# A change to a kernel

A Trainium2 kernel in Tile. Each change is traced through the code before it is run; then its result is given, and at the end why.

## The inputs

From the reference program:

~~~python
kernel_name = 'mk_flamingo_gated_d1_seqx_r4_244abd'
def setup_inputs(seed: int=0):
    np.random.seed(seed)
    _w = jnp.asarray
    def _rec_inputs():
        import jax
        import jax.numpy as jnp
        _rk = jax.random.key(seed)
        x = -0.000125 + 0.9999 * jax.random.normal(jax.random.fold_in(_rk, 1), (4, 512, 512), jnp.float32)
        _lenS = 512 - jax.random.randint(jax.random.fold_in(_rk, 7), (4,), 0, max(1, 512 // 4) + 1, jnp.int32)
        _lenS2 = 512 - jax.random.randint(jax.random.fold_in(_rk, 8), (4,), 0, max(1, 512 // 4) + 1, jnp.int32)
        itok_BxS_13_99985 = jax.random.randint(jax.random.fold_in(_rk, 11), (4, 512), 13, 99986, jnp.int32)
        _ctx_2048P = jax.random.normal(jax.random.fold_in(_rk, 12), (4, 16, 512), jnp.float32)
        _ctx_2048c = jax.random.dirichlet(jax.random.fold_in(_rk, 512), 0.3 * jnp.ones((16,), jnp.float32), (4, 512))
        _ctx_2048t = jnp.einsum('bsk,bkd->bsd', _ctx_2048c, _ctx_2048P)
        _ctx_2048t = _ctx_2048t * jax.lax.rsqrt(jnp.mean(jnp.square(_ctx_2048t)) + 1e-12) * 0.953939
        ctx_2048 = 6.82029e-06 + 0.0200006 * (_ctx_2048t + 0.3 * jax.random.normal(jax.random.fold_in(_rk, 612), (4, 512, 512), jnp.float32))
        _g = jax.random.normal(jax.random.fold_in(_rk, 9001), (2, 1), jnp.float32)
        _g = jnp.sign(_g) * jnp.maximum(jnp.abs(_g), 1.0) + (_g == 0) * 1.0
        g_xattn = _g[0]
        g_ffn = _g[1]
        return (x, itok_BxS_13_99985, ctx_2048, g_xattn, g_ffn)
    x, itok_BxS_13_99985, ctx_2048, g_xattn, g_ffn = _rec_inputs()
    def _L0_xattn_setup():
        import jax, jax.numpy as jnp
        import numpy as np
        B, S, D = (4, 1024, 512)
        E = 4
        F = 2048 // E
        VOCAB = 25000
        key = jax.random.key(seed)
        k1, k2, k3, k4, k5 = jax.random.split(key, 5)
        hidden_states = jax.random.normal(k1, (B, S, D), dtype=jnp.float32)
        token_ids = jax.random.randint(k2, (B, S), 0, VOCAB, dtype=jnp.int64)
        Wg = jax.random.normal(k3, (E, F, D), dtype=jnp.float32) * 0.02
        Wu = jax.random.normal(k4, (E, F, D), dtype=jnp.float32) * 0.02
        Wd = jax.random.normal(k5, (E, D, F), dtype=jnp.float32) * 0.02
        return {'hidden_states': hidden_states, 'token_ids': token_ids, 'Wg': Wg, 'Wu': Wu, 'Wd': Wd}
    _L0_xattn_all = _L0_xattn_setup()
    _L0_xattn_in = {k: v for k, v in _L0_xattn_all.items() if k in ()}
    del _L0_xattn_all
    def _L0_ffn_setup():
        import jax, jax.numpy as jnp
        import numpy as np
        TOP_K = 2
        key = jax.random.key(seed)
        ks = jax.random.split(key, 5)
        B, S, D, INTER, E = (4, 512, 512, 512, 8)
        x = jax.random.normal(ks[0], (B, S, D), dtype=jnp.float32)
        w1 = jax.random.normal(ks[1], (INTER, D), dtype=jnp.float32) * (1.0 / np.sqrt(D))
        w3 = jax.random.normal(ks[2], (INTER, INTER), dtype=jnp.float32) * (1.0 / np.sqrt(INTER))
        w2 = jax.random.normal(ks[3], (D, INTER), dtype=jnp.float32) * (1.0 / np.sqrt(INTER))
        wr = jax.random.normal(ks[4], (E, D), dtype=jnp.float32) * (1.0 / np.sqrt(D))
        return {'x': x, 'w1': w1, 'w3': w3, 'w2': w2, 'wr': wr}
    _L0_ffn_all = _L0_ffn_setup()
    _L0_ffn_in = {k: v for k, v in _L0_ffn_all.items() if k in ('w1', 'w3', 'w2', 'wr')}
    del _L0_ffn_all
    return {'x': x, 'itok_BxS_13_99985': itok_BxS_13_99985, 'ctx_2048': ctx_2048, 'g_xattn': g_xattn, 'g_ffn': g_ffn, 'L0_ffn_w1': _L0_ffn_in['w1'], 'L0_ffn_w3': _L0_ffn_in['w3'], 'L0_ffn_w2': _L0_ffn_in['w2'], 'L0_ffn_wr': _L0_ffn_in['wr']}
~~~

## The kernel

This version passes the check below.

~~~python
from contextlib import ExitStack
import concourse.bass as bass
import concourse.tile as tile
from concourse import mybir
from concourse.masks import make_identity
from concourse._compat import with_exitstack
F32 = mybir.dt.float32
BF16 = mybir.dt.bfloat16
F16 = mybir.dt.float16
I32 = mybir.dt.int32
I16 = mybir.dt.int16
AF = mybir.ActivationFunctionType
ALU = mybir.AluOpType
AX = mybir.AxisListType
SP = mybir.EngineType.SP
ACT = mybir.EngineType.Activation
P = 128
EPS = 1e-5
BOUNDS = (6250.0, 12500.0, 18750.0)
@with_exitstack
def tile_gated_moe_ffn(
    ctx: ExitStack,
    tc: tile.TileContext,
    x: bass.AP,
    ids: bass.AP,
    ctxT: bass.AP,
    g_xattn: bass.AP,
    g_ffn: bass.AP,
    w1T: bass.AP,
    w3T: bass.AP,
    w2T: bass.AP,
    wrT: bass.AP,
    out: bass.AP,
):
    nc = tc.nc
    NT, D = x.shape
    E = ctxT.shape[0] // D
    NR = 8
    Q = wrT.shape[1]
    KC = D // P
    NJ = NT // P
    NP = NJ + 1
    NF = NJ - (E - 1)
    NC = 2 * ((NT - E * (2 * P - 1) + 2 * P - 1) // (2 * P))
    G = P // Q
    assert E == 4 and G == 4
    TB = 1024
    NB = NT // TB
    HB = TB // 2
    TT = HB // P
    assert NB == 2 and KC == 4
    const = ctx.enter_context(tc.tile_pool(name="const", bufs=1))
    MP = 6
    mp = ctx.enter_context(tc.tile_pool(name="mp", bufs=MP))
    xp = ctx.enter_context(tc.tile_pool(name="xp", bufs=6))
    work = ctx.enter_context(tc.tile_pool(name="work", bufs=3))
    small = ctx.enter_context(tc.tile_pool(name="small", bufs=4))
    ps_mm = ctx.enter_context(tc.tile_pool(name="ps_mm", bufs=2, space=bass.MemoryType.PSUM))
    ps_x = ctx.enter_context(tc.tile_pool(name="ps_x", bufs=2, space=bass.MemoryType.PSUM))
    ps_y = ctx.enter_context(tc.tile_pool(name="ps_y", bufs=1, space=bass.MemoryType.PSUM))
    ps_tp = ctx.enter_context(tc.tile_pool(name="ps_tp", bufs=2, space=bass.MemoryType.PSUM))
    ps_acc = ctx.enter_context(tc.tile_pool(name="ps_acc", bufs=1, space=bass.MemoryType.PSUM))
    positions = ExitStack()
    pos = positions.enter_context(tc.tile_pool(name="pos", bufs=1))
    on_the_way = {
        "lane", "atlane0", "atlane1", "atlane2", "passes", "what", "place", "over", "rank_in", "incl",
        "keep", "cum", "hot", "before", "later", "stepped", "behind", "ones", "place0", "number",
        "idt", "pad", "what0", "psum", "padded", "lanes", "inpass",
    }
    def ct_(shape, dtype, name):
        if name in on_the_way:
            return pos.tile(list(shape), dtype, tag=name, name=name)
        return const.tile(list(shape), dtype, tag=name, name=name)
    idt = ct_([P, NJ], I32, "idt")
    nc.sync.dma_start(idt, ids)
    gates = ct_([P, 2], F32, "gates")
    def load_w(src, name):
        w = ct_([P, KC, src.shape[1]], F32, name)
        nc.sync.dma_start(w, src.rearrange("(k p) f -> p k f", p=P))
        return w
    cum = ct_([P, E + 1, NJ], BF16, "cum")
    nc.vector.memset(cum[:, 0, :], 1.0)
    nc.vector.memset(cum[:, E, :], 0.0)
    ones = ct_([P, P], BF16, "ones")
    nc.vector.memset(ones, 1.0)
    keep = ct_([P, E, NJ], F32, "keep")
    nc.vector.memset(keep, 1.0)
    nc.vector.memset(keep[:, :, 0:1], 0.0)
    ones_f = ct_([P, 3 * E], F32, "ones_f")
    nc.vector.memset(ones_f, 1.0)
    extra = ct_([P, 3, E], F32, "extra")
    nc.vector.memset(extra[:, 0:2, :], 0.0)
    nc.vector.memset(extra[:, 2, :], float(Q - 1))
    whole = ct_([P, 3, E], I32, "whole")
    nc.vector.memset(whole[:, 0, :], -2 * P)
    nc.vector.memset(whole[:, 1, :], -P)
    nc.vector.memset(whole[:, 2, :], -Q)
    size = ct_([P, 4, E], I32, "size")
    nc.vector.memset(size[:, 0, :], 0)
    cut = ct_([P, 3 * E + 1], F32, "cut")
    nc.vector.memset(cut, 0.0)
    bounds = ct_([P, E - 1], F32, "bounds")
    for e in range(1, E):
        nc.vector.memset(bounds[:, e - 1 : e], BOUNDS[e - 1])
    NX = 3 * E - 1
    steps = ct_([P, NX], F32, "steps")
    nc.vector.memset(steps, float(D))
    for e in (E, 2 * E):
        nc.vector.memset(steps[:, e - 1 : e], float(-(E - 1) * D))
    before = ct_([P, P], BF16, "before")
    nc.gpsimd.memset(before, -1.0)
    nc.gpsimd.affine_select(
        out=before, in_=before, pattern=[[-1, P]], compare_op=ALU.is_ge,
        fill=0.0, base=0, channel_multiplier=1,
    )
    H = 6
    lane = ct_([P, P, H], I16, "lane")
    nc.gpsimd.iota(lane, pattern=[[1, P], [0, H]], base=0, channel_multiplier=0)
    passes = ct_([P, NP, NJ], I16, "passes")
    nc.gpsimd.iota(passes, pattern=[[P, NP], [0, NJ]], base=0, channel_multiplier=0)
    number = ct_([P, NJ], F16, "number")
    nc.gpsimd.iota(
        number, pattern=[[1, NJ]], base=1, channel_multiplier=NJ,
        allow_small_or_imprecise_dtypes=True,
    )
    NU = NF + (NP - NF) * G
    place0 = ct_([P, NU], F32, "place0")
    nc.gpsimd.iota(
        place0[:, 0:NF], pattern=[[P, NF]], base=0, channel_multiplier=0,
        allow_small_or_imprecise_dtypes=True,
    )
    nc.gpsimd.iota(
        place0[:, NF:NU], pattern=[[Q, NU - NF]], base=NF * P, channel_multiplier=0,
        allow_small_or_imprecise_dtypes=True,
    )
    ident = ct_([P, P], F32, "ident")
    make_identity(nc, ident)
    rank = ct_([P, TT, NR], F32, "rank")
    for e in range(NR):
        nc.gpsimd.memset(rank[:, :, e : e + 1], float(NR - e))
    tg = ct_([P, 2], F32, "tg")
    nc.scalar.activation(tg, ones_f[:, 0:2], AF.Silu)
    nc.vector.tensor_tensor(
        cum[:, 1:E, :],
        idt.unsqueeze(1).to_broadcast([P, E - 1, NJ]),
        bounds.unsqueeze(2).to_broadcast([P, E - 1, NJ]),
        ALU.is_ge,
    )
    hot = ct_([P, E, NJ], BF16, "hot")
    nc.vector.tensor_sub(hot, cum[:, 0:E, :], cum[:, 1 : E + 1, :])
    cnt = ps_mm.tile([P, 2, E, NJ], F32, tag="mm", name="cnt")
    nc.tensor.matmul(cnt[:, 0], ones, hot, start=True, stop=True)
    nc.tensor.matmul(cnt[:, 1], before, hot, start=True, stop=True)
    idle = ps_mm.tile([P, D], F32, tag="mm", name="idle")
    def busy(n):
        for _ in range(n):
            nc.tensor.matmul(idle, ones, ones.unsqueeze(1).to_broadcast([P, D // P, P]), start=True, stop=True)
    busy(10)
    incl = ct_([P, E, NJ], F32, "incl")
    nc.vector.tensor_tensor_scan(
        incl.rearrange("p e j -> p (e j)"),
        keep.rearrange("p e j -> p (e j)"),
        cnt[:, 0].rearrange("p e j -> p (e j)"),
        0.0, ALU.mult, ALU.add,
    )
    num = ct_([P, 3, E], I32, "num")
    nc.vector.tensor_tensor(
        num, incl[:, :, NJ - 1].unsqueeze(1).to_broadcast([P, 3, E]), extra, ALU.add
    )
    nc.vector.tensor_tensor(size[:, 1:4, :], num, whole, ALU.bitwise_and)
    alone = ct_([P, 3, E], I32, "alone")
    nc.vector.tensor_sub(alone, size[:, 1:4, :], size[:, 0:3, :])
    def wide(a):
        return a.unsqueeze(2).to_broadcast([P, E, NJ])
    rank_in = ct_([P, E, NJ], F32, "rank_in")
    nc.vector.tensor_add(rank_in, incl, cnt[:, 1])
    nc.vector.tensor_tensor_scan(
        cut[:, 1 : 3 * E + 1], ones_f, alone.rearrange("p h e -> p (h e)"), 0.0, ALU.mult, ALU.add
    )
    over = ct_([P, 2, E, NJ], F32, "over")
    nc.vector.tensor_tensor(
        over,
        rank_in.unsqueeze(1).to_broadcast([P, 2, E, NJ]),
        size[:, 1:3, :].unsqueeze(3).to_broadcast([P, 2, E, NJ]),
        ALU.is_ge,
    )
    jump = ct_([P, 2, E], F32, "jump")
    nc.vector.tensor_sub(
        jump.rearrange("p h e -> p (h e)"), cut[:, E : 3 * E], cut[:, 1 : 2 * E + 1]
    )
    place = ct_([P, E, NJ], F32, "place")
    nc.vector.tensor_tensor(place, rank_in, wide(cut[:, 0:E]), ALU.add)
    nc.vector.tensor_tensor(
        over, over, jump.unsqueeze(3).to_broadcast([P, 2, E, NJ]), ALU.mult
    )
    start = ct_([P, NX], F32, "start")
    nc.vector.scalar_tensor_tensor(start, cut[:, 1 : 3 * E], 0.0, steps, ALU.is_le, ALU.mult)
    nc.vector.tensor_add(place, place, over[:, 0])
    which0 = ct_([P, 1], I32, "which0")
    with nc.allow_low_precision("whole numbers below 4096"):
        nc.vector.tensor_reduce(which0, start, AX.X, ALU.add)
    nc.vector.tensor_add(place, place, over[:, 1])
    nc.vector.tensor_mul(place, place, hot)
    padded = ct_([P, NJ], I16, "padded")
    with nc.allow_low_precision("whole numbers below 4096"):
        nc.vector.tensor_reduce(padded, place.rearrange("p e j -> p j e"), AX.X, ALU.add)
    lanes = ct_([P, NJ], I16, "lanes")
    nc.vector.tensor_single_scalar(lanes, padded, P - 1, op=ALU.bitwise_and)
    inpass = ct_([P, NJ], I16, "inpass")
    nc.vector.tensor_single_scalar(inpass, padded, -P, op=ALU.bitwise_and)
    what0 = ct_([P, NJ], F16, "what0")
    nc.vector.scalar_tensor_tensor(what0, inpass, 0.0, number, ALU.is_equal, ALU.mult)
    at_lane = []
    for i, j in enumerate(range(0, NJ, H)):
        n = min(H, NJ - j)
        at = ct_([P, P, n], F16, f"atlane{i}")
        nc.vector.tensor_tensor(
            at,
            lane[:, :, 0:n],
            lanes[:, j : j + n].unsqueeze(1).to_broadcast([P, P, n]),
            ALU.is_equal,
        )
        at_lane.extend(at[:, :, k] for k in range(n))
    tok0 = ps_x.tile([P, 1], F32, tag="x", name="tok0")
    for j in range(NJ):
        nc.tensor.matmul(
            tok0, at_lane[j], what0[:, j : j + 1], start=(j == 0), stop=(j == NJ - 1)
        )
    busy(3)
    from_row0 = ct_([P, 1], I32, "from_row0")
    nc.vector.tensor_scalar(from_row0, tok0, -1.0, 0.0, ALU.add, ALU.max)
    what = ct_([P, NP, NJ], F16, "what")
    nc.vector.tensor_tensor(
        what, passes, inpass.unsqueeze(1).to_broadcast([P, NP, NJ]), ALU.is_equal
    )
    nc.vector.tensor_tensor(
        what, what, number.unsqueeze(1).to_broadcast([P, NP, NJ]), ALU.mult
    )
    tok = ps_x.tile([P, NP], F32, tag="x", name="tok")
    for j in range(NJ):
        nc.tensor.matmul(
            tok, at_lane[j], what[:, :, j], start=(j == 0), stop=(j == NJ - 1)
        )
    which = ct_([P, NU], I32, "which")
    later = ct_([P, 3 * E, NU], F32, "later")
    stepped = ct_([P, NX, NU], F32, "stepped")
    busy(10)
    from_row = ct_([P, NP], I32, "from_row")
    nc.vector.tensor_scalar(from_row, tok, -1.0, 0.0, ALU.add, ALU.max)
    nc.vector.tensor_tensor(
        later,
        place0.unsqueeze(1).to_broadcast([P, 3 * E, NU]),
        cut[:, 1 : 3 * E + 1].unsqueeze(2).to_broadcast([P, 3 * E, NU]),
        ALU.is_ge,
    )
    nc.vector.tensor_tensor(
        stepped,
        later[:, 0:NX],
        steps.unsqueeze(2).to_broadcast([P, NX, NU]),
        ALU.mult,
    )
    with nc.allow_low_precision("whole numbers below 4096"):
        nc.vector.tensor_reduce(which, stepped.rearrange("p e n -> p n e"), AX.X, ALU.add)
    first = ct_([P, NU - NF], I32, "first")
    to_row = ct_([P, NP], I32, "to_row")
    def row_tables():
        pad = ct_([P, NP], F32, "pad")
        nc.vector.tensor_scalar(pad, tok, 1.0, float(4 * NT), ALU.is_lt, ALU.mult)
        nc.vector.scalar_tensor_tensor(to_row, tok, -1.0, pad, ALU.add, ALU.add)
        pads = ct_([P, E], F32, "pads")
        nc.vector.tensor_sub(pads, size[:, 3, :], num[:, 0, :])
        behind = ct_([P, E, NU - NF], F32, "behind")
        nc.vector.tensor_tensor(
            behind,
            later[:, 2 * E : 3 * E, NF:NU],
            pads.unsqueeze(2).to_broadcast([P, E, NU - NF]),
            ALU.mult,
        )
        psum = ct_([P, NU - NF], F32, "psum")
        nc.vector.tensor_reduce(psum, behind.rearrange("p e n -> p n e"), AX.X, ALU.add)
        nc.vector.tensor_sub(psum, place0[:, NF:NU], psum)
        nc.vector.tensor_scalar(
            first, psum, float(-(NB - 1) * TB), float(TB), ALU.add, ALU.min
        )
    hT2 = [ct_([P, KC, TB + (Q if b == NB - 1 else 0)], F32, f"hT2_{b}") for b in range(NB)]
    s1 = ct_([P, KC, TB], F32, "s1")
    acc = ps_acc.tile([P, D], F32, tag="acc", name="acc")
    accT = ps_acc.tile([P, KC, NR], F32, tag="acc", name="accT")
    aT = ct_([P, KC, Q], F32, "aT")
    nc.gpsimd.memset(aT, 0.0)
    x_first = ct_([P, P], F32, "x_first")
    nc.gpsimd.memset(x_first, 0.0)
    def moments(xt, mv, name):
        st = small.tile([P, 6], F32, tag="st", name=f"st_{name}")
        nc.vector.bn_stats(st, xt)
        nc.vector.bn_aggr(mv, st)
    def inverse_roots(var, name):
        n = var.shape[1]
        v, r, q, w, rs = (
            small.tile([P, n], F32, tag=f"{t}{n}", name=f"{t}_{name}") for t in ("v", "r", "q", "w", "rs")
        )
        def square():
            if n == 1:
                nc.vector.scalar_tensor_tensor(q, r, v, r, ALU.mult, ALU.mult)
            else:
                nc.vector.tensor_mul(q, r, r)
                nc.vector.tensor_mul(q, q, v)
        nc.vector.tensor_scalar_add(v, var, EPS)
        nc.vector.tensor_scalar(
            r.bitcast(I32), v.bitcast(I32), -0.5, float(0x5F3759DF), ALU.mult, ALU.add
        )
        square()
        nc.vector.tensor_scalar(w, q, 0.375, -1.25, ALU.mult, ALU.add)
        nc.vector.tensor_mul(w, w, q)
        nc.vector.scalar_tensor_tensor(r, w, 1.875, r, ALU.add, ALU.mult)
        square()
        nc.vector.tensor_scalar(q, q, -0.5, 1.5, ALU.mult, ALU.add)
        nc.vector.tensor_mul(rs, r, q)
        return rs
    def transposed(h, name):
        tp = ps_tp.tile([P, KC * P], F32, tag="tp", name=f"tp_{name}")
        for k in range(KC):
            nc.tensor.transpose(tp[:, k * P : (k + 1) * P], h[:, k * P : (k + 1) * P], ident)
        return tp
    order = [0, 1, 2, 3, NF, 4, 5, 6, 7, NF + 1, 8, 9, NF + 2, 10, 11, NF + 3, 12]
    assert sorted(order) == list(range(NP))
    xs, x1s, mvs, rss, hs, hTs, gTs, gs, hs2, mats = {}, {}, {}, {}, {}, {}, {}, {}, {}, {}
    pairs = {}
    late = order[0:3]
    def gather(p):
        xt = xp.tile([P, D], F32, tag="x", name=f"x_{p}")
        nc.gpsimd.indirect_dma_start(
            out=xt,
            out_offset=None,
            in_=x,
            in_offset=bass.IndirectOffsetOnAxis(
                ap=from_row0
                if p == order[0]
                else (from_row if p in order[1:3] else rows_on)[:, p : p + 1],
                axis=0,
            ),
        )
        xs[p] = xt
    def pair_of(p):
        return small.tile([P, 2, 2], F32, tag="mvs", name=f"mvs_{p}")
    def normed(p, xt, mv, rs, name):
        h = work.tile([P, D], F32, tag="h", bufs=3, name=f"h_{name}{p}")
        if rs is None:
            nc.vector.tensor_scalar(h, xt, mv[:, 0:1], None, ALU.subtract)
        else:
            nc.vector.tensor_scalar(h, xt, mv[:, 0:1], rs, ALU.subtract, ALU.mult)
        return h
    def centre(p):
        hs[p] = normed(p, xs[p], mvs.pop(p), None if p in late else rss.pop(p), "a")
    def turn_in(p):
        tp = transposed(hs.pop(p), f"a{p}")
        hTs[p] = work.tile([P, KC * P], F32, tag="hT", bufs=2, name=f"hT_{p}")
        nc.scalar.copy(hTs[p], tp)
    def first_in(p):
        n = D // 2
        raw = work.tile([P, KC * P], F32, tag="h", bufs=3, name=f"raw_{p}")
        for i in range(2):
            tp = ps_tp.tile([P, n], F32, tag="tp", name=f"tp_a{p}_{i}")
            for k in range(n // P):
                c = i * n + k * P
                nc.tensor.transpose(tp[:, k * P : (k + 1) * P], xs[p][:, c : c + P], ident)
            nc.scalar.copy(raw[:, i * n : (i + 1) * n], tp)
        total = small.tile([P, 1], F32, tag="total", name="total")
        nc.vector.tensor_reduce(total, xs[p], AX.X, ALU.add)
        spread = ps_y.tile([P, P], F32, tag="y", name="spread")
        nc.tensor.matmul(spread, total.to_broadcast([P, P]), ident, start=True, stop=True)
        hTs[p] = work.tile([P, KC * P], F32, tag="hT", bufs=2, name=f"hT_{p}")
        for i in range(2):
            half = slice(i * n, (i + 1) * n)
            nc.vector.scalar_tensor_tensor(
                hTs[p][:, half].rearrange("p (k t) -> p k t", t=P),
                spread.unsqueeze(1).to_broadcast([P, n // P, P]),
                -1.0 / D,
                raw[:, half].rearrange("p (k t) -> p k t", t=P),
                ALU.mult,
                ALU.add,
            )
    units = []
    for p in order:
        if p >= NF:
            units.extend(((p,), NF + (p - NF) * G + i) for i in range(G))
        elif p >= NC:
            units.append(((p,), p))
        elif p % 2 == 0:
            units.append(((p, p + 1), p))
    loaded = []
    def load(n):
        for ps, i in units[len(loaded) : len(loaded) + n]:
            at = nc.values_load(
                look_up(i),
                engines=[SP],
                min_val=0,
                max_val=(E - 1) * D,
                skip_runtime_bounds_check_because="an expert's number, times D",
            )
            m = mp.tile([P, KC, D], F32, tag="m", name=f"m_{i}")
            nc.sync.dma_start(m, ctxT[bass.ds(at, D), :].rearrange("(k p) f -> p k f", p=P))
            for p in ps:
                mats.setdefault(p, []).append(m)
            loaded.append(i)
    def load_free(i):
        n = len(loaded)
        while n < len(units) and (
            n < MP or max(order.index(p) for p in units[n - MP][0]) < i
        ):
            n += 1
        load(n - len(loaded))
    def expert_product(out_ps, lhs, p, inside=None):
        n = P // len(mats[p])
        for k in range(KC):
            if k == KC - 1 and inside is not None:
                inside()
            for i, m in enumerate(mats[p]):
                nc.tensor.matmul(
                    out_ps[i * n : (i + 1) * n, :],
                    lhs[:, k * P + i * n : k * P + (i + 1) * n],
                    m[:, k, :],
                    start=(k == 0),
                    stop=(k == KC - 1),
                )
    def up(p, inside=None):
        z = ps_mm.tile([P, D], F32, tag="mm", name=f"z_{p}")
        hT = hTs.pop(p)
        turned = p < NF and p not in late
        if turned:
            for c in range(KC):
                for k in range(KC):
                    nc.tensor.matmul(
                        z[:, c * P : (c + 1) * P],
                        mats[p][0][:, k, c * P : (c + 1) * P],
                        hT[:, k * P : (k + 1) * P],
                        start=(k == 0),
                        stop=(k == KC - 1),
                    )
        else:
            expert_product(z, hT, p, inside)
        g = work.tile(
            [P, D], F32, tag="gT" if turned else "g", bufs=2 if turned else 1, name=f"g_{p}"
        )
        if p in late:
            rs = rss.pop(p)
            nc.scalar.activation(g, z, AF.Silu, scale=rs)
            nc.vector.scalar_tensor_tensor(g, z, rs, g, ALU.mult, ALU.mult)
        else:
            nc.scalar.activation(g, z, AF.Silu)
            nc.vector.tensor_mul(g, z, g)
        (gTs if turned else gs)[p] = g
    def turn_mid(p):
        if p not in gs:
            return
        tp = transposed(gs.pop(p), f"g{p}")
        gT = work.tile([P, KC * P], F32, tag="gT", bufs=2, name=f"gT_{p}")
        nc.scalar.copy(gT, tp)
        gTs[p] = gT
    def down(p):
        y = ps_mm.tile([P, D], F32, tag="mm", name=f"y_{p}")
        expert_product(y, gTs.pop(p), p)
        mats.pop(p)
        xt = xs.pop(p)
        nc.vector.scalar_tensor_tensor(xt, y, tg[:, 0:1], xt, ALU.mult, ALU.add)
        nc.gpsimd.indirect_dma_start(
            out=out,
            out_offset=bass.IndirectOffsetOnAxis(ap=to_row[:, p : p + 1], axis=0),
            in_=xt,
            in_offset=None,
            bounds_check=NT - 1,
            oob_is_err=False,
        )
        x1s[p] = xt
    def norms(p_in, p_out):
        xt = x1s.pop(p_out)
        mv = mvs[p_in] if p_in is not None else pair_of(p_out)[:, 1]
        both = pairs.pop(p_in) if p_in is not None else None
        if both is None:
            moments(xt, mv, f"f{p_out}")
            rs = inverse_roots(mv[:, 1:2], f"f{p_out}")
            hs2[p_out] = normed(p_out, xt, mv, rs, "f")
            return
        moments(xt, both[:, 0], f"f{p_out}")
        rs = inverse_roots(both[:, :, 1], f"f{p_out}")
        hs2[p_out] = normed(p_out, xt, both[:, 0], rs[:, 0:1], "f")
        rss[p_in] = rs[:, 1:2]
    def look_at(p):
        pairs[p] = pair_of(p)
        mvs[p] = pairs[p][:, 1]
        moments(xs[p], mvs[p], f"a{p}")
    def turn_out(p):
        tp = transposed(hs2.pop(p), f"f{p}").rearrange("p (k t) -> p k t", k=KC)
        if p < NF:
            b, t = divmod(p, TB // P)
            nc.scalar.copy(hT2[b][:, :, t * P : (t + 1) * P], tp)
            return
        for i in range(G):
            n = (p - NF) * G + i
            place = NF * P + n * Q - (NB - 1) * TB
            at = nc.values_load(
                first[0:1, n : n + 1],
                engines=[ACT],
                min_val=min(place - E * (Q - 1), TB),
                max_val=min(place, TB),
                skip_runtime_bounds_check_because="its place less at most E (Q - 1) pads, at most TB",
            )
            nc.scalar.copy(hT2[NB - 1][:, :, bass.ds(at, Q)], tp[:, :, i * Q : (i + 1) * Q])
    def route(b, lt):
        def st(name, shape=(P, TT, NR)):
            return small.tile(list(shape), F32, tag=name, name=f"{name}_{b}")
        def wide(a):
            return a.unsqueeze(2).to_broadcast([P, TT, NR])
        def first_max(src, i):
            mx = st(f"mx{i}", (P, TT))
            nc.vector.tensor_reduce(mx, src, AX.X, ALU.max)
            oh = st(f"oh{i}")
            nc.vector.tensor_tensor(oh, src, wide(mx), ALU.is_equal)
            nc.vector.tensor_mul(oh, oh, rank)
            rk = st(f"rk{i}", (P, TT))
            nc.vector.tensor_reduce(rk, oh, AX.X, ALU.max)
            nc.vector.tensor_tensor(oh, oh, wide(rk), ALU.is_equal)
            return mx, oh
        l1 = lt[:, :, 0:NR]
        m1, oh1 = first_max(l1, 1)
        l2 = st("l2")
        nc.vector.scalar_tensor_tensor(l2, oh1, -1e30, l1, ALU.mult, ALU.add)
        m2, oh2 = first_max(l2, 2)
        d = st("d", (P, TT))
        nc.vector.tensor_sub(d, m1, m2)
        yield
        half = st("half", (P, TT))
        nc.scalar.activation(half, d, AF.Tanh, scale=0.5)
        yield
        p1 = st("p1", (P, TT))
        nc.vector.tensor_scalar(p1, half, 0.5, 0.5, ALU.mult, ALU.add)
        p2 = st("p2", (P, TT))
        nc.vector.tensor_scalar(p2, half, -0.5, 0.5, ALU.mult, ALU.add)
        g = small.tile([P, TT, Q], F32, tag="g", bufs=4, name=f"g_{b}")
        nc.gpsimd.memset(g, 0.0)
        nc.vector.tensor_tensor(oh1, oh1, wide(p1), ALU.mult)
        nc.vector.tensor_tensor(oh2, oh2, wide(p2), ALU.mult)
        nc.vector.tensor_add(g[:, :, 0:NR], oh1, oh2)
        return g
    def sums_of_w1():
        h = D // 2
        a11, a12 = w1[:, 0:2, 0:h], w1[:, 2:4, 0:h]
        a21, a22 = w1[:, 0:2, h:D], w1[:, 2:4, h:D]
        ss = [ffp.tile([P, 2, h], F32, tag=f"S{i}", name=f"S{i}") for i in (1, 2, 4)]
        ss.insert(2, a21)
        w1_sums.extend((a11, a12, a22, ss))
        nc.vector.tensor_add(ss[0], a21, a22)
        yield
        nc.vector.tensor_sub(ss[1], ss[0], a11)
        yield
        nc.vector.tensor_sub(ss[2], a11, a21)
        yield
        nc.vector.tensor_sub(ss[3], a12, ss[1])
        yield
    def sums_of_w3():
        h = D // 2
        b11, b12 = w3[:, 0:2, 0:h], w3[:, 0:2, h:D]
        b21, b22 = w3[:, 2:4, 0:h], w3[:, 2:4, h:D]
        ts = [ffp.tile([P, 2, h], F32, tag=f"V{i}", name=f"V{i}") for i in range(1, 5)]
        w3_sums.extend((b11, b21, b22, ts))
        nc.vector.tensor_sub(ts[0], b12, b11)
        yield
        nc.vector.tensor_sub(ts[1], b22, ts[0])
        yield
        nc.vector.tensor_sub(ts[2], b22, b12)
        yield
        nc.vector.tensor_sub(ts[3], b21, ts[1])
        yield
    def sums_of_hT(b):
        lgs = [logits(b, half) for half in range(2)]
        b11, b12 = hT2[b][:, 0:2, 0:HB], hT2[b][:, 0:2, HB:TB]
        b21, b22 = hT2[b][:, 2:4, 0:HB], hT2[b][:, 2:4, HB:TB]
        ts = [ffp.tile([P, 2, HB], F32, tag=f"T{i}", name=f"T{i}_{b}") for i in (1, 2, 4)]
        ts.insert(2, b12)
        nc.vector.tensor_sub(ts[0], b12, b11)
        lts[b] = [turned(b, half, lg) for half, lg in enumerate(lgs)]
        nc.vector.tensor_sub(ts[1], b22, ts[0])
        nc.vector.tensor_sub(ts[2], b22, b12)
        nc.vector.tensor_sub(ts[3], b21, ts[1])
        return b11, b21, b22, ts
    def first_layer(b):
        a11, a12, a22, (sa1, sa2, sa3, sa4) = w1_sums
        b11, b21, b22, (t1, t2, t3, t4) = hT_sums[b]
        xs_, c1s, u2s, ys, c7s = {}, {}, {}, {}, {}
        late = []
        def product(out_ps, a, bb, c, start):
            for k in range(2):
                nc.tensor.matmul(
                    out_ps,
                    a[:, k, c * P : (c + 1) * P],
                    bb[:, k, :],
                    start=start and k == 0,
                    stop=k == 1,
                    skip_group_check=True,
                )
        def kept(ps, name, c):
            t = ffp.tile([P, HB], F32, tag=name, name=f"{name}_{b}_{c}")
            nc.scalar.copy(t, ps)
            return t
        def active(m, half, ps, other=None):
            to = s1[:, m, half * HB : (half + 1) * HB]
            if other is not None:
                nc.vector.tensor_add(to, ps, other)
                late.append(to)
            else:
                nc.scalar.activation(to, ps, AF.Silu)
        def catch_up():
            for to in late:
                nc.scalar.activation(to, to, AF.Silu)
            late.clear()
        def p1(c):
            xs_[c] = ps_x.tile([P, HB], F32, tag="x", name=f"X_{b}_{c}")
            product(xs_[c], a11, b11, c, True)
            c1s[c] = kept(xs_[c], "c1", c)
        def p2(c):
            z = ps_mm.tile([P, HB], F32, tag="mm", name=f"Z_{b}_{c}")
            product(z, a12, b21, c, True)
            active(c, 0, z, c1s.pop(c))
        def p6(c):
            product(xs_[c], sa2, t2, c, False)
            u2s[c] = kept(xs_[c], "u2", c)
        def p7(c):
            ys[c] = ps_y.tile([P, HB], F32, tag="y", name=f"Y_{b}_{c}")
            product(ys[c], sa3, t3, c, True)
            c7s[c] = kept(ys[c], "c7", c)
        def p5(c):
            product(xs_[c], sa1, t1, c, False)
            active(2 + c, 1, xs_[c], c7s.pop(c))
        def p4(c):
            product(ys[c], a22, t4, c, False)
            active(2 + c, 0, ys.pop(c), u2s.pop(c))
        def p3(c):
            product(xs_[c], sa4, b22, c, False)
            active(c, 1, xs_.pop(c))
        todo = [
            (p1, 0), (p2, 0), (p1, 1), (p2, 1), (p6, 0), (p7, 0), (p5, 0),
            (p4, 0), (p3, 0), (p6, 1), (p7, 1), (p5, 1), (p4, 1), (p3, 1),
        ]
        for i, (f, c) in enumerate(todo):
            f(c)
            if i % 2 == 1:
                yield
                catch_up()
    def logits(b, half):
        lg = ps_x.tile([P, P], F32, tag="x", name=f"lg_{b}_{half}")
        for k in range(KC):
            cols = hT2[b][:, k, half * HB : (half + 1) * HB].rearrange("p (t c) -> p t c", t=TT)
            for i in range(P // Q):
                nc.tensor.matmul(
                    lg[i * Q : (i + 1) * Q, :],
                    wr[:, k, :],
                    cols[:, :, i * Q : (i + 1) * Q],
                    start=(k == 0),
                    stop=(k == KC - 1),
                )
        return lg
    def turned(b, half, lg):
        lt = small.tile([P, TT, Q], F32, tag="lt", bufs=2, name=f"lt_{b}_{half}")
        nc.vector.transpose(lt.rearrange("p t q -> p (t q)"), lg)
        return lt
    def ffn(b):
        gs_ = []
        def routes():
            for half in range(2):
                gs_.append((yield from route(2 * b + half, lts[b][half])))
        looking = routes()
        for i, _ in enumerate(first_layer(b)):
            if i == 1:
                pay()
            if i > 1:
                next(looking, None)
            yield
        yield from coupled(b, 0, gs_)
        if b < NB - 1:
            yield from coupled(b, 2, gs_)
        else:
            yield from last_tiles(b, gs_)
    def gated(b, half, t, part=None):
        c0, n = (0, D) if part is None else (part * D // 2, D // 2)
        v = ps_mm.tile([P, n], F32, tag="mm", name=f"v_{b}_{half}_{t}_{c0}")
        for k in range(KC):
            nc.tensor.matmul(
                v,
                s1[:, k, half * HB + t * P : half * HB + (t + 1) * P],
                w3[:, k, c0 : c0 + n],
                start=(k == 0),
                stop=(k == KC - 1),
            )
        s2 = work.tile([P, n], F32, tag="s2", bufs=5, name=f"s2_{b}_{half}_{t}_{c0}")
        nc.scalar.activation(s2, v, AF.Silu)
        return s2
    def add(i, g, t, s2, start, stop):
        nc.tensor.matmul(
            acc[i * Q : (i + 1) * Q, :],
            g[:, t, :],
            s2,
            start=start,
            stop=stop,
            skip_group_check=True,
        )
    def pay():
        for a in owed:
            add(*a)
        owed.clear()
    def coupled(b, c0, gs_):
        n = D // 2
        b11, b21, b22, (t1, t2, t3, t4) = w3_sums
        cs = (c0, c0 + 1)
        a11s, a12s, a22s, sums = [], [], [], []
        for c in cs:
            lo, hi = slice(c * P, (c + 1) * P), slice(HB + c * P, HB + (c + 1) * P)
            a11, a12, a21, a22 = s1[:, 0:2, lo], s1[:, 2:4, lo], s1[:, 0:2, hi], s1[:, 2:4, hi]
            sa = [
                ffp.tile([P, 2, P], F32, tag=f"A{i}", bufs=2, name=f"A{i}_{b}_{c}")
                for i in (1, 2, 4)
            ]
            nc.vector.tensor_add(sa[0], a21, a22)
            nc.vector.tensor_sub(sa[1], sa[0], a11)
            sa.insert(2, a21)
            a11s.append(a11), a12s.append(a12), a22s.append(a22), sums.append(sa)
        for sa, a11, a12 in zip(sums, a11s, a12s):
            nc.vector.tensor_sub(sa[2], a11, sa[2])
            nc.vector.tensor_sub(sa[3], a12, sa[1])
        def product(to, a, bb, start):
            for k in range(2):
                nc.tensor.matmul(
                    to,
                    a[:, k, :],
                    bb[:, k, :],
                    start=start and k == 0,
                    stop=k == 1,
                    skip_group_check=True,
                )
        def keep_(name):
            return ffp.tile([P, 2, n], F32, tag=name, name=f"{name}_{b}_{c0}_v")
        def s2_tiles(half):
            return [
                work.tile([P, D], F32, tag="s2", bufs=5, name=f"s2_{b}_{half}_{c}") for c in cs
            ]
        xs_ = []
        c1 = keep_("c1")
        for i in range(2):
            xs_.append(ps_x.tile([P, n], F32, tag="x", name=f"X_{b}_{cs[i]}_v"))
            product(xs_[i], a11s[i], b11, True)
            nc.scalar.copy(c1[:, i, :], xs_[i])
        pay()
        lows = s2_tiles(0)
        z = ps_mm.tile([P, 2, n], F32, tag="mm", name=f"Z_{b}_{c0}_v")
        for i in range(2):
            product(z[:, i, :], a12s[i], b21, i == 0)
        for i in range(2):
            nc.vector.tensor_add(lows[i][:, 0:n], z[:, i, :], c1[:, i, :])
        yield
        u2, c7 = keep_("u2"), keep_("c7")
        for i in range(2):
            product(xs_[i], sums[i][1], t2, False)
            nc.scalar.copy(u2[:, i, :], xs_[i])
        y = ps_y.tile([P, 2, n], F32, tag="y", name=f"Y_{b}_{c0}_v")
        for i in range(2):
            product(y[:, i, :], sums[i][2], t3, i == 0)
        nc.scalar.copy(c7, y)
        for i in range(2):
            nc.scalar.activation(lows[i][:, 0:n], lows[i][:, 0:n], AF.Silu)
        yield
        highs = s2_tiles(1)
        for i in range(2):
            product(xs_[i], sums[i][0], t1, False)
            nc.vector.tensor_add(highs[i][:, n:D], xs_[i], c7[:, i, :])
        for i in range(2):
            product(y[:, i, :], a22s[i], t4, False)
        for i in range(2):
            nc.vector.tensor_add(highs[i][:, 0:n], y[:, i, :], u2[:, i, :])
        yield
        for i in range(2):
            product(xs_[i], sums[i][3], b22, False)
            nc.scalar.activation(lows[i][:, n:D], xs_[i], AF.Silu)
        for i in range(2):
            nc.scalar.activation(highs[i], highs[i], AF.Silu)
        first_, last_ = b == 0 and c0 == 0, b == NB - 1
        owed.extend((i, gs_[0], cs[i], lows[i], first_, False) for i in range(2))
        owed.extend((2 + i, gs_[1], cs[i], highs[i], first_, last_) for i in range(2))
        yield
    def last_tiles(b, gs_):
        g = gs_[1]
        def add_turned(t, k, s2):
            nc.tensor.matmul(
                accT[:, k, :],
                s2,
                g[:, t, 0:NR],
                start=(t == TT - 2 and k == 0),
                stop=(t == TT - 1 and k == KC - 1),
                skip_group_check=True,
            )
        s2s = [gated(b, 0, TT - 2)]
        pay()
        yield
        s2s.append(gated(b, 0, TT - 1))
        yield
        s2s.append(gated(b, 1, TT - 2))
        yield
        for i in range(2):
            add(i, gs_[0], TT - 2 + i, s2s[i], False, True)
        a = work.tile([P, D], F32, tag="g", bufs=1, name="a")
        nc.scalar.copy(a, acc)
        half0 = gated(b, 1, TT - 1, 0)
        for k in range(KC):
            add_turned(TT - 2, k, s2s[2][:, k * P : (k + 1) * P])
        tp = transposed(a, "sum")
        nc.vector.tensor_reduce(
            aT[:, :, 0:NR],
            tp.rearrange("p (k t q) -> p k q t", k=KC, t=TT)[:, :, 0:NR, :],
            AX.X,
            ALU.add,
        )
        def finish(i, s2):
            n = KC // 2
            for k in range(n):
                add_turned(TT - 1, i * n + k, s2[:, k * P : (k + 1) * P])
            ks = slice(i * n, (i + 1) * n)
            nc.vector.tensor_add(aT[:, ks, 0:NR], aT[:, ks, 0:NR], accT[:, ks, :])
        finish(0, half0)
        half1 = gated(b, 1, TT - 1, 1)
        out_product(0, KC // 2)
        finish(1, half1)
    o = []
    def out_product(i0, i1):
        if not o:
            o.append(ps_mm.tile([P, P], F32, tag="mm", name="o"))
        for i in range(i0, i1):
            for k in range(KC):
                nc.tensor.matmul(
                    o[0][k * Q : (k + 1) * Q, :],
                    aT[:, i, :],
                    w2[:, i, k * P : (k + 1) * P],
                    start=(i == 0),
                    stop=(i == KC - 1),
                )
    SHORT = 1
    last = {b: max(i for i, p in enumerate(order) if min(p // (TB // P), NB - 1) == b) for b in range(NB)}
    running, hT_sums, lts, w1_sums, w3_sums = [], {}, {}, [], []
    def step():
        if running:
            r = next(running[0], 0)
            if r == 0:
                running.pop(0)
            if r in (0, SHORT):
                step()
    held = ct_([P, NU], I32, "held")
    def look_up(i):
        return which0[0:1, :] if i == order[0] else held[0:1, i : i + 1]
    rows_on = ct_([P, NP], I32, "rows_on")
    load(1)
    for p in order[0:3]:
        gather(p)
    first_in(order[0])
    both = {p: pair_of(p) for p in order[0:4:2]}
    for i, p in enumerate(order[0:4]):
        mvs[p] = both[order[i - i % 2]][:, i % 2]
    moments(xs[order[0]], mvs[order[0]], "a0")
    nc.vector.tensor_copy(rows_on, from_row)
    nc.vector.tensor_copy(held[0:1, 1:NU], which[0:1, 1:NU])
    for p in order[3:6]:
        gather(p)
    def scales(p0, p1):
        rs = inverse_roots(both[p0][:, :, 1], f"a{p0}")
        rss[p0], rss[p1] = rs[:, 0:1], rs[:, 1:2]
    moments(xs[order[1]], mvs[order[1]], "a1")
    centre(order[1])
    scales(order[0], order[1])
    moments(xs[order[2]], mvs[order[2]], "a2")
    centre(order[2])
    load(1)
    nc.sync.dma_start(gates[:, 0:1], g_xattn.to_broadcast([P, 1]))
    nc.sync.dma_start(gates[:, 1:2], g_ffn.to_broadcast([P, 1]))
    up(order[0], inside=lambda: turn_in(order[1]))
    row_tables()
    positions.close()
    ffp = ctx.enter_context(tc.tile_pool(name="ffp", bufs=1))
    load_free(1)
    up(order[1], inside=lambda: turn_mid(order[0]))
    turn_in(order[2])
    moments(xs[order[3]], mvs[order[3]], "a3")
    scales(order[2], order[3])
    centre(order[3])
    look_at(order[4])
    nc.scalar.activation(tg, gates, AF.Tanh)
    down(order[0])
    turn_mid(order[1])
    norms(order[4], order[0])
    summing = sums_of_w1()
    summing3 = sums_of_w3()
    owed = []
    for i in range(2, NP + 2):
        if i < NP:
            up(order[i])
        if i + 1 < NP:
            turn_in(order[i + 1])
        if i + 2 < NP:
            centre(order[i + 2])
        if i + 3 < NP:
            look_at(order[i + 3])
        if i + 4 < NP:
            gather(order[i + 4])
        if i <= NP:
            down(order[i - 1])
        load_free(i)
        turn_out(order[i - 2])
        if i <= NP:
            norms(order[i + 3] if i + 3 < NP else None, order[i - 1])
        step()
        if i > NP:
            step()
        if 6 <= i < 10:
            next(summing)
        if 10 <= i < 14:
            next(summing3)
        if i == 4:
            w1 = load_w(w1T, "w1")
            wr = load_w(wrT, "wr")
        if i == 8:
            w3 = load_w(w3T, "w3")
        if i == 12:
            w2 = load_w(w2T, "w2")
        if i < NP:
            turn_mid(order[i])
        for b in range(NB):
            if last[b] == i - 2:
                hT_sums[b] = sums_of_hT(b)
                running.append(ffn(b))
        if last[0] != i - 2:
            step()
    fetched = False
    while running:
        step()
        if not fetched and len(running) == 1:
            for k in range(KC):
                nc.sync.dma_start(x_first[k * Q : k * Q + NR, :], out[0:NR, k * P : (k + 1) * P])
            fetched = True
    out_product(KC // 2, KC)
    ob = work.tile([P, P], F32, tag="ob", bufs=1, name="ob")
    nc.vector.scalar_tensor_tensor(ob, o[0], tg[:, 1:2], x_first, ALU.mult, ALU.add)
    for k in range(KC):
        eng = nc.sync if k % 2 == 0 else nc.scalar
        eng.dma_start(out[0:NR, k * P : (k + 1) * P], ob[k * Q : k * Q + NR, :])
def kernel(
    x, itok_BxS_13_99985, ctx_2048, g_xattn, g_ffn, L0_ffn_w1, L0_ffn_w3, L0_ffn_w2, L0_ffn_wr
):
    import numpy as np
    import concourse.bacc as bacc
    from concourse.bass_utils import run_bass_kernel_spmd
    x = np.asarray(x)
    B, S, D = x.shape
    c = np.asarray(ctx_2048)
    given = {
        "x": x.reshape(B * S, D),
        "ids": np.asarray(itok_BxS_13_99985).reshape(P, -1),
        "ctxT": c.transpose(0, 2, 1).reshape(-1, D),
        "g_xattn": np.asarray(g_xattn).reshape(1, 1),
        "g_ffn": np.asarray(g_ffn).reshape(1, 1),
        "w1T": np.asarray(L0_ffn_w1).T,
        "w3T": np.asarray(L0_ffn_w3).T,
        "w2T": np.asarray(L0_ffn_w2).T,
        "wrT": np.pad(np.asarray(L0_ffn_wr).T, ((0, 0), (0, 32 - len(L0_ffn_wr)))),
    }
    nc = bacc.Bacc("TRN2", target_bir_lowering=False, num_devices=1)
    arrays, args = {}, []
    for name, a in given.items():
        a = np.ascontiguousarray(a)
        arrays[f"in_{name}_dram"] = a
        args.append(
            nc.dram_tensor(
                f"in_{name}_dram", a.shape, mybir.dt.from_np(a.dtype), kind="ExternalInput"
            ).ap()
        )
    args.append(nc.dram_tensor("out_0_dram", (B * S, D), F32, kind="ExternalOutput").ap())
    with tile.TileContext(nc) as tc, tc.manual_schedule():
        tile_gated_moe_ffn(tc, *args)
    r = run_bass_kernel_spmd(nc, [arrays], core_ids=[0])
    return np.asarray(r.results[0]["out_0_dram"]).reshape(B, S, D)
~~~

## The check

Each version is built for the chip and then run in the instruction-level simulator with its race detector on. The run must end, and the outputs must be finite and agree with the reference within bounds. A version can fail by a data race, a semaphore race, a deadlock, NaN or inf, wrong values, a read of memory that it has not written, or a refusal by the build. The simulator fills memory that was never written with NaN and refuses most reads of bytes that still belong to an earlier tile. Tile gives a tile its slot at its first write; tiles of one tag take their slots in the order in which the code first writes them, while other ready work may be reordered; a deadlock over slots is found when the kernel is built.

## Change 1, to the kernel above

~~~diff
--- before.py
+++ after.py
@@ -282,7 +282,15 @@
         nc.vector.tensor_scalar(
             first, psum, float(-(NB - 1) * TB), float(TB), ALU.add, ALU.min
         )
-    hT2 = [ct_([P, KC, TB + (Q if b == NB - 1 else 0)], F32, f"hT2_{b}") for b in range(NB)]
+    NS = TB // P
+    SETS = NS // G
+    hT_sets = [ct_([P, G, KC, P], F32, f"hT_set{b}") for b in range(SETS)]
+    hT_last = ct_([P, KC, TB + Q], F32, "hT_last")
+    def inputs(b, half):
+        if b == 0:
+            return hT_sets[half].rearrange("p g k c -> p k g c")
+        return hT_last[:, :, half * HB : (half + 1) * HB].rearrange("p k (g c) -> p k g c", g=TT)
+    assert NB == 2 and SETS == 2
     s1 = ct_([P, KC, TB], F32, "s1")
     acc = ps_acc.tile([P, D], F32, tag="acc", name="acc")
     accT = ps_acc.tile([P, KC, NR], F32, tag="acc", name="accT")
@@ -325,7 +333,7 @@
     order = [0, 1, 2, 3, NF, 4, 5, 6, 7, NF + 1, 8, 9, NF + 2, 10, 11, NF + 3, 12]
     assert sorted(order) == list(range(NP))
     xs, x1s, mvs, rss, hs, hTs, gTs, gs, hs2, mats = {}, {}, {}, {}, {}, {}, {}, {}, {}, {}
-    pairs = {}
+    pairs, scaled = {}, {}
     late = order[0:3]
     def gather(p):
         xt = xp.tile([P, D], F32, tag="x", name=f"x_{p}")
@@ -481,10 +489,40 @@
             rs = inverse_roots(mv[:, 1:2], f"f{p_out}")
             hs2[p_out] = normed(p_out, xt, mv, rs, "f")
             return
+        if p_out < NS:
+            x1s[p_out] = xt
         moments(xt, both[:, 0], f"f{p_out}")
         rs = inverse_roots(both[:, :, 1], f"f{p_out}")
-        hs2[p_out] = normed(p_out, xt, both[:, 0], rs[:, 0:1], "f")
         rss[p_in] = rs[:, 1:2]
+        if p_out < NS:
+            shift = small.tile([P, 1], F32, tag="shift", name=f"shift_{p_out}")
+            nc.vector.scalar_tensor_tensor(
+                shift, both[:, 0, 0:1], -1.0, rs[:, 0:1], ALU.mult, ALU.mult
+            )
+            scaled[p_out] = rs[:, 0:1], shift
+        else:
+            hs2[p_out] = normed(p_out, xt, both[:, 0], rs[:, 0:1], "f")
+    def norm_out(p):
+        rs, shift = scaled.pop(p)
+        h = work.tile([P, D], F32, tag="h", bufs=3, name=f"h_f{p}")
+        nc.scalar.activation(h, x1s.pop(p), AF.Identity, bias=shift, scale=rs)
+        hs2[p] = h
+    def turned_set(b):
+        part = s1.rearrange("p k t -> p (k t)")[:, b * KC * HB : (b + 1) * KC * HB]
+        return part.rearrange("p (q c) -> p q c", q=4)
+    def turn_set(p):
+        b, i = divmod(p, 4)
+        nc.vector.transpose(
+            turned_set(b).rearrange("p q (k i t) -> p k q i t", i=4, t=Q)[:, :, :, i, :],
+            hs2.pop(p).rearrange("p (k q t) -> p k q t", k=KC, q=4),
+        )
+    def exchange(b, gs_, eng):
+        for g in gs_:
+            for q in range(4):
+                eng.dma_start(
+                    hT_sets[b][q * Q : (q + 1) * Q, g].rearrange("p k c -> p (k c)"),
+                    turned_set(b)[g * Q : (g + 1) * Q, q, :],
+                )
     def look_at(p):
         pairs[p] = pair_of(p)
         mvs[p] = pairs[p][:, 1]
@@ -492,8 +530,8 @@
     def turn_out(p):
         tp = transposed(hs2.pop(p), f"f{p}").rearrange("p (k t) -> p k t", k=KC)
         if p < NF:
-            b, t = divmod(p, TB // P)
-            nc.scalar.copy(hT2[b][:, :, t * P : (t + 1) * P], tp)
+            t = p - NS
+            nc.scalar.copy(hT_last[:, :, t * P : (t + 1) * P], tp)
             return
         for i in range(G):
             n = (p - NF) * G + i
@@ -505,7 +543,7 @@
                 max_val=min(place, TB),
                 skip_runtime_bounds_check_because="its place less at most E (Q - 1) pads, at most TB",
             )
-            nc.scalar.copy(hT2[NB - 1][:, :, bass.ds(at, Q)], tp[:, :, i * Q : (i + 1) * Q])
+            nc.scalar.copy(hT_last[:, :, bass.ds(at, Q)], tp[:, :, i * Q : (i + 1) * Q])
     def route(b, lt):
         def st(name, shape=(P, TT, NR)):
             return small.tile(list(shape), F32, tag=name, name=f"{name}_{b}")
@@ -573,9 +611,9 @@
         yield
     def sums_of_hT(b):
         lgs = [logits(b, half) for half in range(2)]
-        b11, b12 = hT2[b][:, 0:2, 0:HB], hT2[b][:, 0:2, HB:TB]
-        b21, b22 = hT2[b][:, 2:4, 0:HB], hT2[b][:, 2:4, HB:TB]
-        ts = [ffp.tile([P, 2, HB], F32, tag=f"T{i}", name=f"T{i}_{b}") for i in (1, 2, 4)]
+        left, right = inputs(b, 0), inputs(b, 1)
+        b11, b12, b21, b22 = left[:, 0:2], right[:, 0:2], left[:, 2:4], right[:, 2:4]
+        ts = [ffp.tile([P, 2, TT, P], F32, tag=f"T{i}", name=f"T{i}_{b}") for i in (1, 2, 4)]
         ts.insert(2, b12)
         nc.vector.tensor_sub(ts[0], b12, b11)
         lts[b] = [turned(b, half, lg) for half, lg in enumerate(lgs)]
@@ -593,7 +631,7 @@
                 nc.tensor.matmul(
                     out_ps,
                     a[:, k, c * P : (c + 1) * P],
-                    bb[:, k, :],
+                    bb[:, k],
                     start=start and k == 0,
                     stop=k == 1,
                     skip_group_check=True,
@@ -649,7 +687,7 @@
     def logits(b, half):
         lg = ps_x.tile([P, P], F32, tag="x", name=f"lg_{b}_{half}")
         for k in range(KC):
-            cols = hT2[b][:, k, half * HB : (half + 1) * HB].rearrange("p (t c) -> p t c", t=TT)
+            cols = inputs(b, half)[:, k]
             for i in range(P // Q):
                 nc.tensor.matmul(
                     lg[i * Q : (i + 1) * Q, :],
@@ -896,44 +934,61 @@
     summing3 = sums_of_w3()
     owed = []
     for i in range(2, NP + 2):
+        behind_ = order[i - 2]
         if i < NP:
             up(order[i])
         if i + 1 < NP:
             turn_in(order[i + 1])
+        if behind_ < NS:
+            norm_out(behind_)
         if i + 2 < NP:
             centre(order[i + 2])
         if i + 3 < NP:
             look_at(order[i + 3])
         if i + 4 < NP:
             gather(order[i + 4])
+        if behind_ == NS - 1:
+            turn_set(behind_)
         if i <= NP:
             down(order[i - 1])
         load_free(i)
-        turn_out(order[i - 2])
+        if behind_ == NS - 1:
+            exchange(1, range(3), nc.sync)
+            exchange(1, range(3, 4), nc.gpsimd)
+        if i == 8:
+            w1 = load_w(w1T, "w1")
+            wr = load_w(wrT, "wr")
+        if i in (6, 7, 8):
+            exchange(0, ((0, 1), (2,), (3,))[i - 6], nc.sync)
+        if i == 12:
+            w3 = load_w(w3T, "w3")
+        if i == 15:
+            w2 = load_w(w2T, "w2")
+        if behind_ >= NS:
+            turn_out(behind_)
+        if i == 12:
+            turn_mid(order[i])
+            hT_sums[0] = sums_of_hT(0)
+            running.append(ffn(0))
+        step()
         if i <= NP:
             norms(order[i + 3] if i + 3 < NP else None, order[i - 1])
-        step()
         if i > NP:
             step()
-        if 6 <= i < 10:
+        for _ in range({10: 1, 11: 2, 12: 1}.get(i, 0)):
             next(summing)
-        if 10 <= i < 14:
+        if i in (14, 15):
             next(summing3)
-        if i == 4:
-            w1 = load_w(w1T, "w1")
-            wr = load_w(wrT, "wr")
-        if i == 8:
-            w3 = load_w(w3T, "w3")
-        if i == 12:
-            w2 = load_w(w2T, "w2")
-        if i < NP:
+            next(summing3)
+        if i < NP and i != 12:
             turn_mid(order[i])
-        for b in range(NB):
-            if last[b] == i - 2:
-                hT_sums[b] = sums_of_hT(b)
-                running.append(ffn(b))
-        if last[0] != i - 2:
+        if i == NP + 1:
+            hT_sums[1] = sums_of_hT(1)
+            running.append(ffn(1))
+        else:
             step()
+        if behind_ in hs2:
+            turn_set(behind_)
     fetched = False
     while running:
         step()
~~~

### Trace

1. Hunks in order.
 - `hT2` becomes two `hT_sets` tiles [P,4,4,128] plus `hT_last` [P,4,1056], with the view `inputs(b, half)`.
 - `norms` defers tiles below `NS` = 8 through `scaled` and a new tag `shift`. `norm_out` writes an `h` tile on ScalarE.
 - `turn_set` uses `s1` as scratch for DVE transposes, and `exchange` moves it by DMA into `hT_sets`.
 - `turn_out` and the register-offset copy go to `hT_last`.
 - `sums_of_hT`, `product` and `logits` take the 4-D views.
 - The main loop moves the weight loads, the `summing` calls, the start of `ffn(0)` and the `step()` calls.

2. Constants: NT 2048, NJ 16, NP 17, NF 13, KC 4, Q 32, TT 4, HB 512. Bytes per partition before: 16384 + 16896. After: 8192 + 8192 + 16896. The totals are equal, and `shift` adds a few small slots, so space is not a concern here.

3. Are deferred statistics ready? Before the loop, `norms(order[4], order[0])` pops `pairs[13]`, sets `x1s[0]` again and sets `scaled[0]`. At i=2 `norm_out(0)` reads both. Its affine is rs*x - mean*rs, which equals the old (x-mean)*rs. `rs2` and `shift` have 4 buffers with one allocation per trip and are read one trip later. That is covered.

4. Does `xp` with 6 slots still suffice? At trip i, `norm_out(order[i-2])` stands before `gather(order[i+4])`, which takes that tile's slot. The six tiles i-1 to i+4 then fill the pool. The reader precedes the reuse.

5. Do the three `h` slots suffice? First trips: raw_0, a1, a2 and a3 come first, then `norm_out(0)` takes a1's slot and centre of order[4] takes a2's. Trip 3 takes a3's slot (read by `turn_in` in trip 2) and f0's (read by `turn_set` at the end of trip 2). Trip 5 is the mixed one: f3, a(order[7]), then the h of tile 13. The last takes the slot of order[6], which `turn_in` read that trip. Trip 6 takes f3's slot after `turn_set(3)`. No reader comes after the reuse.

6. Is the new layout right? `turn_set` takes h as (k q t) and transposes 32x32 blocks. Partition g*32+f at (q,k,i,t) then holds token g*32+t of tile i, feature k*128+q*32+f. `exchange` puts it at partition q*32+f, slot (g,k,(i t)). So partition and k give the right feature. Columns are ordered g,i,t instead of i,g,t. `logits` and `first_layer` read the same `inputs`, and block 0's tokens only enter a sum in `acc`, so the permutation drops out. Every q and g is covered: set 0 by (0,1),(2),(3); set 1 by range(3) and 3.

7. Are the transpose and the matmul views legal? The transpose has a partition dim and three free dims with equal shapes [P,4,4,32], fp32, SBUF to SBUF. The Trainium skill does not say anything against that pattern. The moving operand `bb[:, k]` is [P,4,128], 512 columns, as `busy` already feeds to a [P,512] output.

8. Are the exchanges after their sources? Tiles 0..3 are turned by the end of i=5 and exchanged at i=6,7,8. Tiles 4..7 sit at order indices 5..8. Tile 7 is turned at i=10 before `exchange(1, ...)`. `s1` is next written by `first_layer(0)` at i=12 and later; the tile accesses give that write-after-read edge.

9. Weights: `w1` and `wr` load at i=8. `summing` advances 1, 2, 1 at i=10, 11, 12. The first step at i=12 uses only a11 and a12, and `w1_sums` is already filled. S4 comes before p3. `w3` loads at i=12 and its four sums are made at i=14 and 15. Are they early enough? That needs the step count.

10. Steps of `ffn(0)`. `first_layer` has 14 entries and yields on odd ones: 7 yields. Each `coupled` yields 4 times. Total 15, and none yields `SHORT`, so `step` never recurses meanwhile. New schedule: i=12 gives steps 1,2; i=13 gives 3,4; i=14 gives 5,6; i=15 gives 7,8. `coupled(0,0)` begins at step 8, after the w3 sums. That part closes.

11. Continue: i=16 gives 9,10; i=17 gives 11,12; i=18 gives 13 (`step()`) and 14 (`if i > NP: step()`). Then `if i == NP + 1:` runs `sums_of_hT(1)`. In the passing code `ffn(0)` was appended at i=10. Trips 11 to 17 gave 14 steps and trip 18 two more: 16, so it was exhausted before `sums_of_hT(1)`. Now it has had only 14.

12. Where does it stand after 14? 7 + 4 + 3 is the third yield of `coupled(0, 2)`. Still to come is `product(xs_[i], sums[i][3], b22, False)` and `nc.scalar.activation(lows[i][:, n:D], xs_[i], AF.Silu)`. So X_0_2_v and X_0_3_v, tag `x` of `ps_x`, are both live.

13. What does `sums_of_hT(1)` ask for? `lgs = [logits(b, half) for half in range(2)]` makes two tiles of tag `x` in the same pool, `bufs=2`. Both slots belong to the X tiles. The first matmul into lg_1_0 has to wait for X_0_2_v's last accessor. That accessor is traced later, when `while running: step()` resumes `ffn(0)`.

14. Can another order rescue it? The remaining X products do not read lg, so a free scheduler could place them first. But the kernel is built under `tc.manual_schedule()`, whose name says the written order is kept. The lg matmuls then precede the X matmuls on TensorE's queue, where matmuls start and complete in program order. The lg matmul waits for a slot freed only behind it: a cycle. How `manual_schedule` treats a blocked tile is not printed.

15. Other pools at that point: the `coupled(0,2)` z is finished and `y` is fully read. T1, T2 and T4 of block 1 replace tiles last read in `first_layer(0)`. Only tag `x` is over-subscribed.

16. Weighing: layout, lifetimes and weight timing hold. The one fault is starting block 1's logits two steps too early, with both `ps_x` slots held by accumulators whose last use is behind them in TensorE order. The forecast is that the build reports a deadlock over slots. The doubt that remains is whether the scheduler may move the X products ahead.

Verdict before the run: it deadlocks (chance of passing: 13 in 100).

### Result

The version deadlocked.

~~~text
DeadlockException: Deadlock detected!
Tile lg_1_0_2148 (needed by I-2149, InstMatmult from kernel.py::692) is waiting for a slot of tag 'x' of pool 'ps_x' (bufs=2); all of that tag's slots are held by X_0_2_v_2091, X_0_3_v_2095.
If the tiles on a line above must be live at the same time, raise bufs= for their tag or give some of them another tag.
  line 1036, in kernel: with tile.TileContext(nc) as tc, tc.manual_schedule():
~~~

## Trying a fix

Steps 11 to 13 found it: lg_1_0, the tile of the message, needs one of the two `ps_x` slots held by X_0_2_v and X_0_3_v, with `ffn(0)` stopped after step 14. A repair must finish `ffn(0)` before `sums_of_hT(1)`.

~~~diff
--- before.py
+++ after.py
@@ -984,4 +984,6 @@
             turn_mid(order[i])
         if i == NP + 1:
+            while running:
+                step()
             hT_sums[1] = sums_of_hT(1)
             running.append(ffn(1))
~~~

Step 15 writes the last products into both X tiles and the copies out of them; step 16 exhausts `ffn(0)` and empties `running`. Both slots then have every reader ahead of lg_1_0, as in the passing kernel. No tile or byte is added. The remaining risk is a fault that the build stop hid: the blockwise transpose on four-dimensional views or the exchanges through `s1`. Their indices and dependencies recount correctly, so passing is likely. Chance of passing: 80 in 100.

The patched version passed the check.

The pass confirms that running `ffn(0)` out before `sums_of_hT(1)` cures the deadlock; the patched version was not run on a chip. It leaves the rest of change 1 as it is. The try's "must finish `ffn(0)`" is too strict: by the code's count, one further `step()` anywhere ahead of block 1's logits in trip 18 would do. For "the copies out of them" read the SiLU activations that read the X tiles.

## Why change 1 failed

The deciding rule is in the message: a tile waits while all slots of its tag are held, and here the uses that would free them are written behind the waiting matmul. The starting kernel has the same `coupled` lines and also puts lg in tag `x`. It was protected only by the earlier start of `ffn(0)` at i=10. The patch keeps the start at i=12 and puts the last uses of both X tiles ahead of block 1's logits again.

On a chip. The build stops while the instructions are being ordered, so no program exists and nothing reaches a chip.

The trace in hindsight. One detail is false: step 16 says that block 1's logits start two steps too early. By the code one step is enough, because the 15th already issues the last uses of both X tiles; the 16th only exhausts the generator, and the patched version runs both. Steps 10 to 13 decided it. Step 14 rested on a guess, that `tc.manual_schedule()` keeps the written order "whose name says"; the deadlock report settles that the X products were not moved ahead of the logits. The patched version keeps the layout, slot and weight-timing hunks unchanged, which supports the conclusions of steps 3 to 6, 8 and 9 in the simulator, though no run tested one of those hunks alone.

To carry over. When a change moves the start of a generator that holds tiles across yields, count its yields against the steps left before the next code that writes new tiles of the same tag. Where the tag has too few free slots for them, check that the last use of each held tile whose slot they need comes first.
